# A change to a kernel

A Trainium2 kernel in raw Bass. Each change is traced through the code before it is run; then its result is given, and at the end why.

## The inputs

From the reference program:

~~~python
kernel_name = 'mk_perceiver_d1_seqx_r4_9be328'
~~~

The reference program's inputs, by name, type and shape:

~~~text
x: float32 [16, 64, 256]
ctx_1024: float32 [16, 1601, 256]
L0_xattn_Wq: float32 [256, 256]
L0_xattn_bq: float32 [256]
L0_xattn_Wk: float32 [256, 256]
L0_xattn_bk: float32 [256]
L0_xattn_Wv: float32 [256, 256]
L0_xattn_bv: float32 [256]
L0_xattn_Wo: float32 [256, 256]
L0_xattn_bo: float32 [256]
L0_attn_Wqkv: float32 [256, 768]
L0_attn_bqkv: float32 [768]
L0_attn_Wout: float32 [256, 256]
L0_attn_bout: float32 [256]
L0_ffn_wg: float32 [256, 8]
L0_ffn_W: float32 [8, 256, 256]
L0_ffn_b: float32 [8, 256]
~~~

## The kernel

This version passes the check below. Parts that the changes do not touch are left out, as marked.

~~~python
import numpy as np
import concourse.bass as bass
from concourse import mybir
from contextlib import ExitStack
P = 128
D = 256
KT = D // P
HEADS = 16
DH = D // HEADS
B = 16
SQ = 64
SK = 1601
NCH = -(-SK // P)
SKP = SK + SK % 2
LAST = SK - (NCH - 1) * P
HP = HEADS // 2
TILES = B * SQ // P
E = 8
CAP = B * SQ // E
EPS = 1e-5
VW = 66
OW = 65
NPAR = 4
NSB = 2
QSENT = 16 * 3 * 4
LANES = 4
C_ID, C_TRI, C_MASK, C_J, C_DESC, C_ROPE = 0, 128, 256, 264, 266, 274
NCONST = C_ROPE + 2 * DH
NPIECE = -(-SK // 512)
KUNITS = KT * NPIECE
VUNITS = -(-NCH // 2)
NKV = KUNITS + VUNITS
MUNITS = HP * NPIECE
NM = MUNITS + 2
KV_SLOTS = [[0, 1], [2, 3], [8, 9], [4], [5], [6], [7, 10], [11], [12], [13], [], [], [14]]
M_COUNT = [0, 0, 0, 2, 3, 3, 3, 3, 3, 4, 4, 4, 3]
M_SLOTS = [list(range(sum(M_COUNT[:k]), sum(M_COUNT[:k + 1]))) for k in range(NCH)]
PE_ORDER = "0mKm1mwWKm"
PE_FIRST = "KmR0mK1mwWKm"
DVE_ORDER = "mmpaKmKm"
DVE_FIRST = "KmmpaKmKm"
ACT_ORDER = "0K1K"
ACT_FIRST = "KR0K1K"
LOW_AT = [0, 0, 0, 0]
SHIFT_SLOT = 10
SHIFT_POS = [M_SLOTS[SHIFT_SLOT][0], NM - 1]
def q_at(hp):
    return 2 * (hp % 4) + hp // 4
def front_pos(m):
    return m + (m >= SHIFT_POS[0])
KV_POS = {u: n for n, u in enumerate(u for slot in KV_SLOTS for u in slot)}
GPS_CHUNKS = list(range(4, NCH))
DVE_CHUNKS = [k for k in range(NCH) if k not in GPS_CHUNKS]
def piece(n):
    return n * 512, min(512, SK - n * 512)
def keys_of(k):
    return k * P, (P if k < NCH - 1 else LAST)
ONES2 = float(np.array([0x3F803F80], np.uint32).view(np.float32)[0])
class Step:
    def __init__(self, i, u):
        self.i, self.u, self.par = i, u, u % 2
        self.front = i is not None or u < B
        self.attend = i is not None or 1 <= u <= B
        self.tail = i is not None or u >= 2
    def at(self, n, c):
        return n * self.u + c if self.i is None else self.i * (2 * n) + (n * self.u + c)
    def half(self, c):
        return self.u // 2 + c if self.i is None else self.i + (self.u // 2 + c)
def wait(eng, sem, step, n, c):
    if step.i is None and n * step.u + c <= 0:
        return
    assert n * step.u + c > 0
    eng.wait_ge(sem, step.at(n, c))
def run_steps(eng, emit, upto, last):
    emit(Step(None, 0))
    emit(Step(None, 1))
    with eng.Fori(0, (upto - 2) // 2) as i:
        emit(Step(i, 2))
        emit(Step(i, 3))
    for u in range(upto, last):
        emit(Step(None, u))
def last_use(k, slots_now, slots_before):
    for j in range(k - 1, -1, -1):
        if slots_now[j] == slots_now[k]:
            return j
    n = len(slots_before)
    for j in range(n - 1, -1, -1):
        if slots_before[j] == slots_now[k]:
            return j - n
    raise ValueError(k)
S_BANK = [h % NSB for h in range(2 * NCH)]
P_SLOT = [[(k + par) % NPAR for k in range(NCH)] for par in range(2)]
S_PREV = [last_use(h, S_BANK, S_BANK) for h in range(2 * NCH)]
P_PREV = [[last_use(k, P_SLOT[par], P_SLOT[1 - par]) for k in range(NCH)] for par in range(2)]
def build(nc, x, ctxT, wqT, wkT, wvT, bqk, woT, wqkv, wout, brows, wg, weT, be, consts, ones2, out):
    f32, bf16 = mybir.dt.float32, mybir.dt.bfloat16
    ALU, ACT, AX = mybir.AluOpType, mybir.ActivationFunctionType, mybir.AxisListType
    ctx = ExitStack()
    with ctx:
        def sb(name, shape, dt=f32):
            return ctx.enter_context(nc.sbuf_tensor(name, shape, dt))
        def sem(name):
            return ctx.enter_context(nc.semaphore(name))
        cst = sb("cst", [P, NCONST])
        ident, tri = cst[:, C_ID:C_ID + P], cst[:, C_TRI:C_TRI + P]
        mask8, jmask = cst[:, C_MASK:C_MASK + 8], cst[:, C_J:C_J + 2]
        desc, rope = cst[:, C_DESC:C_DESC + E], cst[:, C_ROPE:C_ROPE + 2 * DH]
        ident_bf = sb("ident_bf", [P, P], bf16)
        ones_f = sb("ones_f", [P, P])
        half_neg = sb("half_neg", [P, TILES])
        x_all = sb("x_all", [P, TILES * D])
        att_all = sb("att_all", [P, TILES * D])
# ... lines 113 to 138 left out
        qhi = [plow[0], plow[1]]
        qlo = [plow[2], plow[3]]
        qbd_hi = kstack[1][:, 0:4, :].rearrange("p a n -> p (a n)")[:, 0:B * 2 * P]\
            .rearrange("p (b t c) -> p b t c", b=B, t=KT)
        qbd_lo = kstack[1][:, 4:8, :].rearrange("p a n -> p (a n)")[:, 0:B * 2 * P]\
            .rearrange("p (b t c) -> p b t c", b=B, t=KT)
        q_dram = nc.dram_tensor("q_stacked", [B, 96, HP, P], bf16, kind="Internal").ap()
# ... lines 146 to 153 left out
        be_sb = sb("be_sb", [E, D])
        brow = sb("brow", [P, 6, D])
        we_sb = [cbuf[k][:, :, :].rearrange("p k n -> p (k n)")[:, 0:E * D] for k in range(KT)]
# ... lines 157 to 161 left out
        def carve(n):
            r = min(r for r in range(len(rooms)) if used[r] + n <= rooms[r].shape[1])
            used[r] += n
            return rooms[r][:, used[r] - n:used[r]]
        lanes = range(LANES)
# ... lines 167 to 172 left out
        vbd = [carve(2 * D).rearrange("p (b h j d) -> p b h j d", b=2, h=HP, j=2) for _ in lanes]
        rows_in = [carve(D) for _ in lanes]
        rows_T = [carve(D).rearrange("p (k n) -> p k n", k=KT) for _ in lanes]
        x_a = [carve(D) for _ in lanes]
        x_b = [carve(D) for _ in lanes]
        def lane_tiles(name, shape):
            return [sb(f"{name}_{n}", shape) for n in lanes]
        smax, ssum, srec = (lane_tiles(n, [P, HEADS]) for n in ("smax", "ssum", "srec"))
        stats, mv, ve, rs = lane_tiles("stats", [P, 6]), lane_tiles("mv", [P, 2]), lane_tiles("ve", [P, 1]), \
            lane_tiles("rs", [P, 1])
        lg, ex, eq, mask, keep, wgt = (lane_tiles(n, [P, E]) for n in ("lg", "ex", "eq", "mask", "keep", "wgt"))
        before = lane_tiles("before", [P, E])
        lmax, lneg, lsum, first, gate, spare = (lane_tiles(n, [P, 1]) for n in
                                                ("lmax", "lneg", "lsum", "first", "gate", "spare"))
        wT = lane_tiles("wT", [E, P])
        ps_kv = ctx.enter_context(nc.psum_tensor("ps_kv", [P, 2, 512], f32))
        ps_front = ctx.enter_context(nc.psum_tensor("ps_front", [P, 2, 512], f32))
        ps_score = ctx.enter_context(nc.psum_tensor("ps_score", [P, NSB, 512], f32))
        ps_out = ctx.enter_context(nc.psum_tensor("ps_out", [P, 2, 512], f32))
        bank = [[pair[:, n, :] for n in range(2)] for pair in (ps_kv, ps_front, ps_score, ps_out)]
        ld_ones = sem("ld_ones")
        ld_x, ld_c, ld_w, ld_wq, ld_b, ld_t, ld_e = (
            sem(n) for n in ("ld_x", "ld_c", "ld_w", "ld_wq", "ld_b", "ld_t", "ld_e"))
        ones_set, chain0, ve0_rdy, rs0_rdy = (sem(n) for n in ("ones_set", "chain0", "ve0_rdy", "rs0_rdy"))
        fills_set = sem("fills_set")
        h0_rdy, h0T_ps, h0T_rdy, q_ps, q_rdy, qbd_rdy, q_sent, w_rdy = (
            sem(n) for n in ("h0_rdy", "h0T_ps", "h0T_rdy", "q_ps", "q_rdy", "qbd_rdy", "q_sent", "w_rdy"))
# ... lines 200 to 210 left out
        ev = {n: sem("t_" + n) for n in (
            "att_b", "attT_ps", "attT", "o_ps", "xb", "x1", "stats1", "agg1", "var1", "rs1", "x_b",
            "h1", "h1T_ps", "h1T", "qk_ps", "qk", "v_ps", "v", "rotA", "rotB", "rot",
            "rT_ps", "rT", "kbd", "s_ps0", "s_ps1", "smax0", "smax1", "sub0", "sub1", "exp",
            "ssum", "srec", "pT_ps0", "pT_ps1", "pT", "pv_ps", "att2", "att2T_ps", "att2T",
            "w_ps", "x2", "stats2", "agg2", "var2", "rs2", "h2", "h2T_ps", "h2T",
            "lg_ps", "lg", "lmax", "lneg", "ranked", "first", "mask", "ex", "gate", "loc_ps",
            "keep", "before", "wgt", "wT_ps", "wT", "b_ps", "y0", "y", "out")}
        e_ps = [sem(f"t_e_ps{n}") for n in range(E // 2)]
        y_step = [sem(f"t_y_step{n}") for n in lanes]
        def added(group, n):
            return group * E + n
        def values(eng, group):
            return [eng.snap(group * LANES + (n + 1)) for n in lanes]
        block = ctx.enter_context(nc.Block())
        def kv_bank(step, u):
            return ps_kv[:, (KV_POS[u] + NKV * step.par) % 2, :]
        def c_high(par, k, n0, n):
            return cbuf[par][:, k, :].bitcast(bf16)[:, 2 * n0 + 1:2 * (n0 + n):2]
        def p_high(slot, c0, n):
            return prob[slot][:, :].bitcast(bf16)[:, 2 * c0 + 1:2 * (c0 + n):2]
        @block.sync
        def _(sp):
            sp.dma_start(x_all[:, :].rearrange("p (t d) -> p t d", t=TILES),
                         x.rearrange("(t p) d -> p t d", p=P)).then_inc(ld_x, 16)
            sp.dma_start(wq_sb, wqT.rearrange("(k p) n -> p k n", p=P)).then_inc(ld_wq, 16)
            sp.dma_start(cbuf[0][:, :, :], ctxT[0].rearrange("(k p) n -> p k n", p=P)).then_inc(c_loaded[0], 16)
            def steps(step):
                par = step.par
                now, nxt = step.at(1, 0), step.at(1, 2)
                wait(sp, score_done, step, 2 * NCH, -2 * NCH)
                src = q_dram[bass.ds(now, 1)] if step.i is not None else q_dram[step.u:step.u + 1]
                sp.dma_start(qstack[par][0:96, :, :], src[0]).then_inc(q_loaded, 16)
                for t in range(KT):
                    wait(sp, kv_free, step, NKV, KV_POS[NPIECE * (t + 1) - 1] + 1)
                    for r in range(4):
                        for g, src in enumerate((khigh, klow, khigh)):
                            sp.dma_start(kstack[par][32 * g:32 * g + 32, 4 * t + r, 0:SK],
                                         src[32 * r:32 * r + 32, t, 0:SK]).then_inc(k_stacked[4 * t + r], 16)
                if step.i is not None or step.u + 2 < B:
                    wait(sp, kv_done, step, NKV, NKV)
                    src = ctxT[nxt] if step.i is None else ctxT[bass.ds(nxt, 1)][0]
                    sp.dma_start(cbuf[par][:, :, :], src.rearrange("(k p) n -> p k n", p=P))\
                        .then_inc(c_loaded[par], 16)
            sp.dma_start(kstack[0][96:98, :, :].rearrange("p a n -> p (a n)").bitcast(f32), ones2).then_inc(ld_ones, 16)
            sp.wait_ge(q_ps, 4)
            sp.dma_start(cbuf[1][:, :, :], ctxT[1].rearrange("(k p) n -> p k n", p=P)).then_inc(c_loaded[1], 16)
            sp.wait_ge(qbd_rdy, 4)
            for g, parts in enumerate((qbd_hi, qbd_hi, qbd_lo)):
                for r in range(4):
                    sp.dma_start(q_dram[:, 32 * g:32 * g + 32, 2 * r:2 * r + 2, :].rearrange("b q t c -> q b (t c)"),
                                 parts[32 * r:32 * r + 32, :, :, :].rearrange("q b t c -> q b (t c)")).then_inc(q_sent, 16)
            sp.wait_ge(q_sent, QSENT)
            sp.dma_start(kstack[1][96:98, :, :].rearrange("p a n -> p (a n)").bitcast(f32), ones2).then_inc(ld_ones, 16)
            run_steps(sp, steps, B - 2, B)
            sp.wait_ge(kv_done, NKV * B)
            for k in range(KT):
                sp.dma_start(we_sb[k].rearrange("p (e n) -> p e n", e=E),
                             weT.rearrange("e (k p) n -> k p e n", p=P)[k]).then_inc(ev["out"] if k else ld_e, 16)
            with sp.Fori(0, TILES // LANES) as group:
                due = values(sp, group)
                for n in lanes:
                    row = sp.snap(group * (LANES * P) + n * P)
                    sp.wait_ge(ev["y"], due[n])
                    sp.wait_ge(ld_x, 16)
                    sp.dma_start(out[bass.ds(row, P), :], x_b[n]).then_inc(ev["out"], 16)
            sp.wait_ge(ev["out"], 16 * TILES + 16)
        @block.gpsimd
        def _(pool):
            nc.gpsimd.memset(ones_f[:, :], 1.0).then_inc(ones_set, 1)
            nc.gpsimd.memset(half_neg[:, :], -0.5).then_inc(ones_set, 1)
            pool.dma_start(cst[:, :], consts).then_inc(ld_c, 16)
            pool.dma_start(w_f[0][:, :, :], wkT.rearrange("(k p) n -> p k n", p=P)).then_inc(ld_w, 16)
            pool.dma_start(w_f[1][:, :, :], wvT.rearrange("(k p) n -> p k n", p=P)).then_inc(ld_w, 16)
            pool.dma_start(bcol[:, :, :], bqk).then_inc(ld_b, 16)
            pool.wait_ge(ones_set, 2)
            pool.wait_ge(ve0_rdy, 1)
            nc.gpsimd.tensor_tensor(rs0[:, :], ve0[:, :], half_neg[:, :], ALU.pow).then_inc(rs0_rdy, 1)
            pool.dma_start(wo_sb[:, :, :], woT.rearrange("(k p) n -> p k n", p=P)).then_inc(ld_t, 16)
            pool.dma_start(wqkv_sb[:, :, :], wqkv.rearrange("(k p) n -> p k n", p=P)).then_inc(ld_t, 16)
            pool.dma_start(wout_sb[:, :, :], wout.rearrange("(k p) n -> p k n", p=P)).then_inc(ld_t, 16)
            pool.dma_start(wg_sb[:, :, :], wg.rearrange("(k p) n -> p k n", p=P)).then_inc(ld_t, 16)
            pool.dma_start(be_sb[:, :], be).then_inc(ld_t, 16)
            pool.dma_start(brow[:, :, :].rearrange("p a n -> p (a n)"), brows.partition_broadcast(P)).then_inc(ld_t, 16)
            def low_context(par, quarter):
                for k in (quarter // 2,):
                    for a, n in (((0, 801), (801, 800))[quarter % 2],):
                        nc.gpsimd.tensor_tensor(clow[par][:, k, a:a + n], cbuf[par][:, k, a:a + n],
                                                c_high(par, k, a, n), ALU.subtract).then_inc(clow_done, 1)
            pool.wait_ge(c_loaded[0], 16)
            for quarter in range(4):
                low_context(0, quarter)
            def steps(step):
                par = step.par
                if step.i is not None or step.u + 1 < B:
                    pool.wait_ge(c_loaded[1 - par], ctx_value(step))
                    wait(pool, kv_done, step, NKV, 0)
                    for quarter in range(4):
                        if LOW_AT[quarter] == 0 or not step.attend:
                            low_context(1 - par, quarter)
                if step.attend:
                    b = 1 - par
                    for nth, k in enumerate(GPS_CHUNKS):
                        if step.i is not None or step.u + 1 < B:
                            for quarter in range(4):
                                if nth and LOW_AT[quarter] == nth:
                                    low_context(1 - par, quarter)
                        _, n = keys_of(k)
                        slot = P_SLOT[b][k]
                        wait(pool, exp_done, step, 2 * NCH, 2 * k + 2 - 2 * NCH)
                        wait(pool, pv_done, step, NCH, P_PREV[b][k] + 1 - NCH)
                        nc.gpsimd.tensor_tensor(plow[slot][0:n, :], prob[slot][0:n, :], p_high(slot, 0, HP * P)[0:n],
                                                ALU.subtract).then_inc(plow_gps, 1)
            def ctx_value(step):
                if step.i is None:
                    return 16 * ((step.u + 1) // 2 + 1)
                return step.i * 16 + 16 * ((step.u + 1) // 2 + 1)
            run_steps(pool, steps, B - 2, B + 2)
            with pool.Fori(0, TILES // LANES) as group:
                due = values(pool, group)
                for a in ("1", "2"):
                    for n in lanes:
                        pool.wait_ge(ev["var" + a], due[n])
                        nc.gpsimd.tensor_tensor(rs[n][:, :], ve[n][:, :], half_neg[:, 0:1], ALU.pow)\
                            .then_inc(ev["rs" + a], 1)
        @block.tensor
        def _(pe):
            pe.wait_ge(ld_c, 16)
# ... lines 339 to 378 left out
            def max_scores(step, m):
                par = step.par
                hp, n = divmod(m, NPIECE)
                n0, nn = piece(n)
                bank_free(step, front_pos(m))
                if n == 0:
                    wait(pe, k_stacked[hp], step, 48, 48)
                if m == 0:
                    wait(pe, q_loaded, step, 16, 16)
                nc.tensor.matmul(ps_front[:, front_pos(m) % 2, 0:nn], qstack[par][0:96, q_at(hp), :], kstack[par][0:96, hp, n0:n0 + nn],
                                 start=True, stop=True).then_inc(m_done, 1)
            def bank_free(step, pos, back=0):
                pos, back = (pos - 2, back) if pos >= 2 else (pos - 2 + NM, back + 1)
                if pos in SHIFT_POS:
                    wait(pe, shift_copied, step, 2, SHIFT_POS.index(pos) + 1 - 2 * back)
                else:
                    wait(pe, m_free, step, MUNITS, pos - (pos > SHIFT_POS[0]) + 1 - MUNITS * back)
            def shift_rows(step, half, back):
                wait(pe, shift_ready, step, 2, half + 1 - 2 * back)
                bank_free(step, SHIFT_POS[half], back)
                for j in range(4):
                    mm = nc.tensor.matmul(ps_front[96:98, SHIFT_POS[half] % 2, j * P:(j + 1) * P],
                                          mparts[:, 4 * half + j, :], ident_bf[:, :], start=True, stop=True,
                                          tile_position=(0, 96))
                mm.then_inc(shift_done, 1)
# ... lines 404 to 438 left out
                def weigh_part(k, half):
                    if k >= 2 and step.attend:
                        weigh(step, k - 2, 1, half)
                    if k < 2 and step.tail:
                        weigh(step, NCH - 2 + k, 2, half)
# ... lines 444 to 465 left out
            run_steps(pe, steps, B, B + 2)
            def transposes(dst, src, need, done, value):
                pe.wait_ge(ev[need], value)
                for j in range(src.shape[1] // P):
                    mm = nc.tensor.transpose(dst[:, j * P:(j + 1) * P], src[:, j * P:(j + 1) * P], ident)
                mm.then_inc(ev[done], 1)
            def product(dst, lhsT, rhs, done):
                for k in range(KT):
                    mm = nc.tensor.matmul(dst, lhsT[:, k, :], rhs(k), start=(k == 0), stop=(k == KT - 1))
                mm.then_inc(done, 1)
            pe.wait_ge(ld_t, 16 * 6)
            pe.wait_ge(ld_e, 16)
            pe.wait_ge(ev["out"], 16)
            pe.wait_ge(ones_set, 2)
            with pe.Fori(0, TILES // LANES) as group:
                due = values(pe, group)
                for n in lanes:
                    transposes(bank[n][0], rows_in[n], "att_b", "attT_ps", due[n])
                for n in lanes:
                    pe.wait_ge(ev["attT"], due[n])
# ... lines 486 to 522 left out
                    pe.wait_ge(ev["h2T"], due[n])
                    product(bank[n][0][:, 0:E], rows_T[n], lambda k: wg_sb[:, k, :], ev["lg_ps"])
                for n in lanes:
                    pe.wait_ge(ev["mask"], due[n])
                    pe.wait_ge(ev["before"], due[n])
                    nc.tensor.matmul(bank[n][1][:, 0:E], tri, mask[n][:, :], start=True, stop=False)
                    nc.tensor.matmul(bank[n][1][:, 0:E], ones_f[:, :], before[n][:, :], start=False, stop=True)\
                        .then_inc(ev["loc_ps"], 1)
                for n in lanes:
                    pe.wait_ge(ev["wgt"], due[n])
                    nc.tensor.transpose(bank[n][0][0:E, 0:P], wgt[n][:, :], ident).then_inc(ev["wT_ps"], 1)
                for n in lanes:
                    pe.wait_ge(ev["wT"], due[n])
                    nc.tensor.matmul(bank[n][1][:, 0:D], wT[n][:, :], be_sb[:, :], start=True, stop=True)\
                        .then_inc(ev["b_ps"], 1)
                for e2 in range(E // 2):
                    for n in lanes:
                        if e2 == 1:
                            pe.wait_ge(ev["y0"], due[n])
                        elif e2 > 1:
                            pe.wait_ge(y_step[n], added(group, 2 * (e2 - 1)))
                        product(bank[n][e2 % 2], rows_T[n], lambda k: we_sb[k][:, 2 * e2 * D:2 * (e2 + 1) * D], e_ps[e2])
        @block.scalar
        def _(act):
            for t in range(TILES):
                act.wait_ge(h0T_ps, t + 1)
                for k, hT in enumerate((h0T, h0T2)):
                    cp = nc.scalar.copy(hT[:, t * P:(t + 1) * P], ps_front[:, t % 2, k * P:(k + 1) * P])
                cp.then_inc(h0T_rdy, 1)
            def high_part(step, u):
                par = step.par
                wait(act, kv_done, step, NKV, KV_POS[u] + 1)
                if u < KUNITS:
                    t, n = divmod(u, NPIECE)
                    n0, nn = piece(n)
                    if n == 0:
                        for r in range(4):
                            wait(act, k_stacked[4 * t + r], step, 48, 0)
                    nc.scalar.activation(khigh[:, t, n0:n0 + nn], kv_bank(step, u)[:, 0:nn], ACT.Identity,
                                         bias=bcol[:, 1, t:t + 1]).then_inc(high_done, 1)
                else:
                    c0 = 2 * (u - KUNITS)
                    nch = min(2, NCH - c0)
                    rows = P if c0 + nch < NCH else LAST
                    if u == KUNITS:
                        wait(act, pv_done, step, NCH, -NCH)
                    nc.scalar.copy(vstack[par][0:rows, c0:c0 + nch, :, 0:32],
                                   kv_bank(step, u)[0:rows, 0:nch * D].rearrange("p (c h d) -> p c h d", c=nch, h=HP))\
                        .then_inc(high_done, 1)
            def exponentials(step, h):
                k, e = divmod(h, 2)
                b = 1 - step.par
                _, nn = keys_of(k)
                slot = P_SLOT[b][k]
                wait(act, score_done, step, 2 * NCH, h + 1 - 2 * NCH)
                if e == 0:
                    wait(act, pv_done, step, NCH, P_PREV[b][k] + 1 - NCH)
                nc.scalar.activation(prob[slot][0:nn, e * 512:e * 512 + 512], ps_score[0:nn, S_BANK[h], :], ACT.Exp)\
                    .then_inc(exp_done, 1)
            def copy_shift(step, half, back):
                wait(act, shift_done, step, 2, half + 1 - 2 * back)
                nc.scalar.copy(qstack[(step.par + back) % 2][96:98, half::2, :],
                               ps_front[96:98, SHIFT_POS[half] % 2, :].rearrange("p (h c) -> p h c", h=4))\
                    .then_inc(shift_copied, 1)
# ... lines 587 to 602 left out
            def evacuate(dst, src, need, done, value):
                act.wait_ge(ev[need], value)
                nc.scalar.copy(dst, src).then_inc(ev[done], 1)
            def transposed(src_bank, name, due):
                for n in lanes:
                    evacuate(flat3(rows_T[n]), bank[n][src_bank][:, 0:D], name + "T_ps", name + "T", due[n])
            with act.Fori(0, TILES // LANES) as group:
# ... lines 610 to 614 left out
                for n in lanes:
                    for g in range(2):
                        act.wait_ge(ev[f"sub{g}"], due[n])
                        e = nc.scalar.activation(sc[n][:, g, :], sc[n][:, g, :], ACT.Exp)
                    e.then_inc(ev["exp"], 1)
                for n in lanes:
                    for g in range(2):
                        act.wait_ge(ev[f"pT_ps{g}"], due[n])
                        cp = nc.scalar.copy(flat3(pT[n])[:, g * 512:(g + 1) * 512], bank[n][g])
                    cp.then_inc(ev["pT"], 1)
                transposed(1, "att2", due)
                transposed(1, "h2", due)
                for n in lanes:
                    act.wait_ge(ev["lneg"], due[n])
                    nc.scalar.activation(ex[n][:, :], lg[n][:, :], ACT.Exp, bias=lneg[n][:, :], accum_out=lsum[n][:, :])\
                        .then_inc(ev["ex"], 1)
                for n in lanes:
                    evacuate(wT[n][:, :], bank[n][0][0:E, 0:P], "wT_ps", "wT", due[n])
        @block.vector
        def _(dve):
            count = [0]
            def link(ins):
                count[0] += 1
                ins.then_inc(chain0, 1)
                dve.wait_ge(chain0, count[0])
            for p in range(2):
                nc.vector.memset(vstack[p][:, :, :, 64:66], 1.0).then_inc(fills_set, 1)
            dve.wait_ge(ld_x, 16)
            for t in range(TILES):
# ... lines 644 to 672 left out
            link(last)
            for o in range(KT):
                last = nc.vector.tensor_copy(qhi[o][:, :], qT[o][:, :])
            link(last)
            for o in range(KT):
                last = nc.vector.tensor_tensor(qlo[o][:, :], qT[o][:, :], qhi[o][:, :], ALU.subtract)
            link(last)
            for o in range(KT):
                for src, dst in ((qhi[o], qbd_hi), (qlo[o], qbd_lo)):
                    for j in range(2):
                        last = nc.vector.tensor_scalar(dst[:, :, o, j * SQ:(j + 1) * SQ],
                                                       src[:, :].rearrange("p (b q) -> p b q", b=B), jmask[:, j:j + 1], None,
                                                       ALU.mult)
                    last.then_inc(qbd_rdy, 1)
            nc.vector.memset(before[0][:, :], 0.0).then_inc(ev["before"], 1)
            def low_prob(step, k):
                b = 1 - step.par
                _, nn = keys_of(k)
                slot = P_SLOT[b][k]
                wait(dve, exp_done, step, 2 * NCH, 2 * k + 2 - 2 * NCH)
                wait(dve, pv_done, step, NCH, P_PREV[b][k] + 1 - NCH)
                nc.vector.tensor_tensor(plow[slot][0:nn, :], prob[slot][0:nn, :], p_high(slot, 0, HP * P)[0:nn],
                                        ALU.subtract).then_inc(plow_dve, 1)
            def low_part(step, u):
                par = step.par
# ... lines 698 to 714 left out
            def maximum(step, m):
                hp, n = divmod(m, NPIECE)
                _, nn = piece(n)
                wait(dve, m_done, step, MUNITS, m + 1)
                nc.vector.reduce_max(maxes[:, hp, n:n + 1], ps_front[:, front_pos(m) % 2, 0:nn], AX.X).then_inc(m_free, 1)
                if m % (MUNITS // 2) == MUNITS // 2 - 1:
                    shift(step, m // (MUNITS // 2))
            def shift(step, half):
                hps = slice(4 * half, 4 * half + 4)
                wait(dve, m_free, step, MUNITS, (half + 1) * (MUNITS // 2))
                if half == 0:
                    wait(dve, shift_done, step, 2, 0)
                nc.vector.tensor_reduce(negmax[:, hps], maxes[:, hps, :], AX.X, ALU.max, negate=True).then_inc(max_done, 1)
                wait(dve, max_done, step, 4, 2 * half + 1)
                nc.vector.tensor_copy(mparts[:, hps, 0], negmax[:, hps]).then_inc(max_done, 1)
                wait(dve, max_done, step, 4, 2 * half + 2)
                nc.vector.tensor_tensor(mparts[:, hps, 1], negmax[:, hps], mparts[:, hps, 0], ALU.subtract)\
                    .then_inc(shift_ready, 1)
# ... lines 733 to 759 left out
            run_steps(dve, steps, B, B + 2)
            def tt(out_, a, b, op, done, value, need=()):
                for name in need:
                    dve.wait_ge(ev[name], value)
                nc.vector.tensor_tensor(out_, a, b, op).then_inc(ev[done], 1)
            def normalise(a, src_ev, due, group):
                for n in lanes:
                    dve.wait_ge(ev[src_ev], due[n])
                    nc.vector.bn_stats(stats[n][:, :], x_a[n]).then_inc(ev["stats" + a], 1)
                for n in lanes:
                    dve.wait_ge(ev["stats" + a], due[n])
                    nc.vector.tensor_copy(spare[n][:, :], x_a[n][:, 0:1])
                    nc.vector.bn_aggr(mv[n][:, :], stats[n][:, :]).then_inc(ev["agg" + a], 1)
                for n in lanes:
                    dve.wait_ge(ev["agg" + a], due[n])
                    nc.vector.tensor_scalar_add(ve[n][:, :], mv[n][:, 1:2], EPS).then_inc(ev["var" + a], 1)
                if a == "1":
                    dve.wait_ge(ev["out"], group * (16 * LANES) + 16)
                    for n in lanes:
                        tt(x_b[n], x_a[n], brow[:, 5, :], ALU.add, "x_b", due[n])
                for n in lanes:
                    dve.wait_ge(ev["rs" + a], due[n])
                    nc.vector.tensor_scalar(rows_in[n], x_a[n], mv[n][:, 0:1], rs[n][:, :], ALU.subtract, ALU.mult)\
                        .then_inc(ev["h" + a], 1)
            heads = lambda a: a.rearrange("p (h d) -> p h d", d=DH)
            by_key = lambda a: a.rearrange("p (h k) -> p h k", h=8)
            dve.wait_ge(ld_t, 16 * 6)
            dve.wait_ge(att_done, 2 * B)
            for n in lanes:
                nc.vector.memset(vbd[n][:, :, :, :, :], 0.0).then_inc(fills_set, 1)
            dve.wait_ge(fills_set, 2 + LANES)
            with dve.Fori(0, TILES // LANES) as group:
                due = values(dve, group)
                for n in lanes:
                    col = dve.snap(group * (LANES * D) + n * D)
                    tt(rows_in[n], att_all[:, bass.ds(col, D)], brow[:, 0, :], ALU.add, "att_b", due[n])
                    tt(x_a[n], x_all[:, bass.ds(col, D)], brow[:, 1, :], ALU.add, "xb", due[n])
                for n in lanes:
                    tt(x_a[n], bank[n][1][:, 0:D], x_a[n], ALU.add, "x1", due[n], ("xb", "o_ps"))
                normalise("1", "x1", due, group)
                for n in lanes:
                    tt(qk[n], bank[n][0], brow[:, 2:4, :].rearrange("p a n -> p (a n)"), ALU.add, "qk", due[n], ("qk_ps",))
                for n in lanes:
                    qh, rh = heads(qk[n]), heads(rot[n])
                    tt(rh[:, :, 0:8], qh[:, :, 0:8], qh[:, :, 1:DH:2], ALU.subtract, "rotA", due[n], ("qk",))
                    tt(rh[:, :, 8:DH], qh[:, :, 8:DH], qh[:, :, 0:DH:2], ALU.add, "rotB", due[n])
                for n in lanes:
                    dve.wait_ge(ev["rotA"], due[n])
                    dve.wait_ge(ev["rotB"], due[n])
                    for a in range(2):
                        part = heads(rot[n][:, a * D:(a + 1) * D])
                        tab = rope[:, a * DH:(a + 1) * DH].unsqueeze(1).to_broadcast([P, HEADS, DH])
                        last = nc.vector.tensor_tensor(part, part, tab, ALU.mult)
                    last.then_inc(ev["rot"], 1)
                for n in lanes:
                    dve.wait_ge(ev["v_ps"], due[n])
                    for b in range(2):
                        rows = slice(64 * b, 64 * b + 64)
                        for j in range(2):
                            vin = bank[n][1][rows, 0:D].rearrange("p (h j d) -> p h j d", h=HP, j=2)[:, :, j, :]
                            bin_ = brow[rows, 4, :].rearrange("p (h j d) -> p h j d", h=HP, j=2)[:, :, j, :]
                            last = nc.vector.tensor_tensor(vbd[n][64 * j:64 * j + 64, b, :, j, :], vin, bin_, ALU.add)
                    last.then_inc(ev["v"], 1)
                for n in lanes:
                    dve.wait_ge(ev["rT"], due[n])
# ... lines 825 to 849 left out
                       ALU.mult, "att2", due[n], ("srec", "pv_ps"))
                for n in lanes:
                    tt(x_a[n], bank[n][0][:, 0:D], x_b[n], ALU.add, "x2", due[n], ("x_b", "w_ps"))
                normalise("2", "x2", due, group)
                for n in lanes:
                    dve.wait_ge(ev["lg_ps"], due[n])
                    nc.vector.tensor_copy(lg[n][:, :], bank[n][0][:, 0:E]).then_inc(ev["lg"], 1)
                for n in lanes:
                    dve.wait_ge(ev["lg"], due[n])
                    nc.vector.reduce_max(lmax[n][:, :], lg[n][:, :], AX.X).then_inc(ev["lmax"], 1)
                for n in lanes:
                    dve.wait_ge(ev["lmax"], due[n])
# ... lines 862 to 867 left out
                for n in lanes:
                    dve.wait_ge(ev["first"], due[n])
                    nc.vector.tensor_scalar(mask[n][:, :], desc, first[n][:, :], None, ALU.is_equal).then_inc(ev["mask"], 1)
                for n in lanes:
                    if n == LANES - 1:
# ... lines 873 to 877 left out
                    nc.vector.reciprocal(gate[n][:, :], lsum[n][:, :]).then_inc(ev["gate"], 1)
                for n in lanes:
                    dve.wait_ge(ev["loc_ps"], due[n])
                    nc.vector.scalar_tensor_tensor(keep[n][:, :], bank[n][1][:, 0:E], float(CAP), mask[n][:, :], ALU.is_lt,
                                                   ALU.mult).then_inc(ev["keep"], 1)
                for n in lanes:
                    dve.wait_ge(ev["keep"], due[n])
                    dve.wait_ge(ev["gate"], due[n])
                    nc.vector.tensor_scalar(wgt[n][:, :], keep[n][:, :], gate[n][:, :], None, ALU.mult)\
                        .then_inc(ev["wgt"], 1)
                for n in lanes:
                    tt(x_b[n], bank[n][1][:, 0:D], x_a[n], ALU.add, "y0", due[n], ("b_ps",))
                for e in range(E):
                    for n in lanes:
                        if e % 2 == 0:
                            dve.wait_ge(e_ps[e // 2], due[n])
                        if e == 0:
                            dve.wait_ge(ev["y0"], due[n])
                        else:
                            dve.wait_ge(y_step[n], added(group, e))
                        nc.vector.scalar_tensor_tensor(x_b[n], bank[n][e // 2 % 2][:, (e % 2) * D:(e % 2 + 1) * D],
                                                       wgt[n][:, e:e + 1], x_b[n], ALU.mult, ALU.add)\
                            .then_inc(y_step[n], 1)
                for n in lanes:
                    dve.wait_ge(y_step[n], added(group, E))
                    nc.vector.tensor_copy(spare[n][:, :], x_b[n][:, 0:1]).then_inc(ev["y"], 1)
_INS = ["x", "ctxT", "wqT", "wkT", "wvT", "bqk", "woT", "wqkv", "wout", "brows", "wg", "weT", "be", "consts", "ones2"]
def shape_constants():
# ... lines 906 to 918 left out
def kernel(**inputs):
# ... lines 920 to 939 left out
    for name in _INS:
        v = _np.ascontiguousarray(arrays[name])
        ins[f"in_{name}"] = v
        args.append(nc.dram_tensor(f"in_{name}", v.shape, _mybir.dt.from_np(v.dtype), kind="ExternalInput").ap())
    args.append(nc.dram_tensor("out_0", (B * SQ, D), _mybir.dt.float32, kind="ExternalOutput").ap())
# ... lines 945 to 948 left out
~~~

## The check

Each version is built for the chip and then run in the instruction-level simulator with its race detector on. The run must end, and the outputs must be finite and agree with the reference within bounds. A version can fail by a data race, a semaphore race, a deadlock, NaN or inf, wrong values, a read of memory that it has not written, or a refusal by the build. The simulator fills memory that was never written with NaN and refuses most reads of bytes that still belong to an earlier tile.

## Change 1, to the kernel above

~~~diff
--- before.py
+++ after.py
@@ -37,7 +37,7 @@
 M_SLOTS = [list(range(sum(M_COUNT[:k]), sum(M_COUNT[:k + 1]))) for k in range(NCH)]
 PE_ORDER = "0mKm1mwWKm"
 PE_FIRST = "KmR0mK1mwWKm"
-DVE_ORDER = "mmpaKmKm"
+DVE_ORDER = "mpammKmK"
 DVE_FIRST = "KmmpaKmKm"
 ACT_ORDER = "0K1K"
 ACT_FIRST = "KR0K1K"
@@ -190,7 +190,7 @@
         ps_score = ctx.enter_context(nc.psum_tensor("ps_score", [P, NSB, 512], f32))
         ps_out = ctx.enter_context(nc.psum_tensor("ps_out", [P, 2, 512], f32))
         bank = [[pair[:, n, :] for n in range(2)] for pair in (ps_kv, ps_front, ps_score, ps_out)]
-        ld_ones = sem("ld_ones")
+        ld_ones, qhi_rdy, qbd_hi_rdy = sem("ld_ones"), sem("qhi_rdy"), sem("qbd_hi_rdy")
         ld_x, ld_c, ld_w, ld_wq, ld_b, ld_t, ld_e = (
             sem(n) for n in ("ld_x", "ld_c", "ld_w", "ld_wq", "ld_b", "ld_t", "ld_e"))
         ones_set, chain0, ve0_rdy, rs0_rdy = (sem(n) for n in ("ones_set", "chain0", "ve0_rdy", "rs0_rdy"))
@@ -220,8 +220,11 @@
         y_step = [sem(f"t_y_step{n}") for n in lanes]
         def added(group, n):
             return group * E + n
-        def values(eng, group):
-            return [eng.snap(group * LANES + (n + 1)) for n in lanes]
+        locations = lambda n: bank[n][1][:, 0:E]
+        weights_T = lambda n: bank[n][1][0:E, P:2 * P]
+        biases = lambda n: bank[n][1][:, D:2 * D]
+        def values(eng, group, ahead=0):
+            return [eng.snap(group * LANES + (n + 1 + ahead)) for n in lanes]
         block = ctx.enter_context(nc.Block())
         def kv_bank(step, u):
             return ps_kv[:, (KV_POS[u] + NKV * step.par) % 2, :]
@@ -255,7 +258,8 @@
             sp.dma_start(kstack[0][96:98, :, :].rearrange("p a n -> p (a n)").bitcast(f32), ones2).then_inc(ld_ones, 16)
             sp.wait_ge(q_ps, 4)
             sp.dma_start(cbuf[1][:, :, :], ctxT[1].rearrange("(k p) n -> p k n", p=P)).then_inc(c_loaded[1], 16)
-            sp.wait_ge(qbd_rdy, 4)
+            sp.wait_ge(qbd_hi_rdy, 2)
+            sp.wait_ge(qbd_rdy, 2)
             for g, parts in enumerate((qbd_hi, qbd_hi, qbd_lo)):
                 for r in range(4):
                     sp.dma_start(q_dram[:, 32 * g:32 * g + 32, 2 * r:2 * r + 2, :].rearrange("b q t c -> q b (t c)"),
@@ -326,13 +330,26 @@
                     return 16 * ((step.u + 1) // 2 + 1)
                 return step.i * 16 + 16 * ((step.u + 1) // 2 + 1)
             run_steps(pool, steps, B - 2, B + 2)
+            def inverse_root(n, a, due):
+                pool.wait_ge(ev["var" + a], due[n])
+                nc.gpsimd.tensor_tensor(rs[n][:, :], ve[n][:, :], half_neg[:, 0:1], ALU.pow).then_inc(ev["rs" + a], 1)
+            pool.wait_ge(ld_t, 16 * 6)
             with pool.Fori(0, TILES // LANES) as group:
                 due = values(pool, group)
-                for a in ("1", "2"):
-                    for n in lanes:
-                        pool.wait_ge(ev["var" + a], due[n])
-                        nc.gpsimd.tensor_tensor(rs[n][:, :], ve[n][:, :], half_neg[:, 0:1], ALU.pow)\
-                            .then_inc(ev["rs" + a], 1)
+                for n in lanes:
+                    pool.wait_ge(ev["y0"], due[n])
+                    col = pool.snap(group * (LANES * D) + n * D)
+                    nc.gpsimd.tensor_tensor(rows_in[n], att_all[:, bass.ds(col, D)], brow[:, 0, :], ALU.add)\
+                        .then_inc(ev["att_b"], 1)
+                    nc.gpsimd.tensor_tensor(x_a[n], x_all[:, bass.ds(col, D)], brow[:, 1, :], ALU.add).then_inc(ev["xb"], 1)
+                for n in lanes:
+                    inverse_root(n, "1", due)
+                pool.wait_ge(ev["out"], group * (16 * LANES) + 16)
+                for n in lanes:
+                    pool.wait_ge(ev["x1"], due[n])
+                    nc.gpsimd.tensor_tensor(x_b[n], x_a[n], brow[:, 5, :], ALU.add).then_inc(ev["x_b"], 1)
+                for n in lanes:
+                    inverse_root(n, "2", due)
         @block.tensor
         def _(pe):
             pe.wait_ge(ld_c, 16)
@@ -473,12 +490,15 @@
                 for k in range(KT):
                     mm = nc.tensor.matmul(dst, lhsT[:, k, :], rhs(k), start=(k == 0), stop=(k == KT - 1))
                 mm.then_inc(done, 1)
+            def experts(n, pair):
+                product(bank[n][pair % 2], rows_T[n], lambda k: we_sb[k][:, 2 * pair * D:2 * (pair + 1) * D], e_ps[pair])
             pe.wait_ge(ld_t, 16 * 6)
             pe.wait_ge(ld_e, 16)
             pe.wait_ge(ev["out"], 16)
             pe.wait_ge(ones_set, 2)
             with pe.Fori(0, TILES // LANES) as group:
                 due = values(pe, group)
+                y0_due = values(pe, group, LANES)
                 for n in lanes:
                     transposes(bank[n][0], rows_in[n], "att_b", "attT_ps", due[n])
                 for n in lanes:
@@ -523,25 +543,29 @@
                     pe.wait_ge(ev["h2T"], due[n])
                     product(bank[n][0][:, 0:E], rows_T[n], lambda k: wg_sb[:, k, :], ev["lg_ps"])
                 for n in lanes:
+                    pe.wait_ge(ev["lg"], due[n])
+                    experts(n, 0)
+                for n in lanes:
                     pe.wait_ge(ev["mask"], due[n])
                     pe.wait_ge(ev["before"], due[n])
-                    nc.tensor.matmul(bank[n][1][:, 0:E], tri, mask[n][:, :], start=True, stop=False)
-                    nc.tensor.matmul(bank[n][1][:, 0:E], ones_f[:, :], before[n][:, :], start=False, stop=True)\
+                    nc.tensor.matmul(locations(n), tri, mask[n][:, :], start=True, stop=False)
+                    nc.tensor.matmul(locations(n), ones_f[:, :], before[n][:, :], start=False, stop=True)\
                         .then_inc(ev["loc_ps"], 1)
                 for n in lanes:
                     pe.wait_ge(ev["wgt"], due[n])
-                    nc.tensor.transpose(bank[n][0][0:E, 0:P], wgt[n][:, :], ident).then_inc(ev["wT_ps"], 1)
+                    nc.tensor.transpose(weights_T(n), wgt[n][:, :], ident).then_inc(ev["wT_ps"], 1)
                 for n in lanes:
                     pe.wait_ge(ev["wT"], due[n])
-                    nc.tensor.matmul(bank[n][1][:, 0:D], wT[n][:, :], be_sb[:, :], start=True, stop=True)\
-                        .then_inc(ev["b_ps"], 1)
-                for e2 in range(E // 2):
+                    nc.tensor.matmul(biases(n), wT[n][:, :], be_sb[:, :], start=True, stop=True).then_inc(ev["b_ps"], 1)
+                for pair in range(1, E // 2):
                     for n in lanes:
-                        if e2 == 1:
-                            pe.wait_ge(ev["y0"], due[n])
-                        elif e2 > 1:
-                            pe.wait_ge(y_step[n], added(group, 2 * (e2 - 1)))
-                        product(bank[n][e2 % 2], rows_T[n], lambda k: we_sb[k][:, 2 * e2 * D:2 * (e2 + 1) * D], e_ps[e2])
+                        if pair == 1:
+                            pe.wait_ge(ev["y0"], y0_due[n])
+                        else:
+                            pe.wait_ge(y_step[n], added(group, 2 * (pair - 1)))
+                        experts(n, pair)
+                for n in lanes:
+                    pe.wait_ge(y_step[n], added(group, E))
         @block.scalar
         def _(act):
             for t in range(TILES):
@@ -549,6 +573,13 @@
                 for k, hT in enumerate((h0T, h0T2)):
                     cp = nc.scalar.copy(hT[:, t * P:(t + 1) * P], ps_front[:, t % 2, k * P:(k + 1) * P])
                 cp.then_inc(h0T_rdy, 1)
+            act.wait_ge(qhi_rdy, 1)
+            for o in range(KT):
+                for j in range(2):
+                    cp = nc.scalar.activation(qbd_hi[:, :, o, j * SQ:(j + 1) * SQ],
+                                              qhi[o][:, :].rearrange("p (b q) -> p b q", b=B), ACT.Copy,
+                                              scale=jmask[:, j:j + 1])
+                cp.then_inc(qbd_hi_rdy, 1)
             def high_part(step, u):
                 par = step.par
                 wait(act, kv_done, step, NKV, KV_POS[u] + 1)
@@ -629,7 +660,7 @@
                     nc.scalar.activation(ex[n][:, :], lg[n][:, :], ACT.Exp, bias=lneg[n][:, :], accum_out=lsum[n][:, :])\
                         .then_inc(ev["ex"], 1)
                 for n in lanes:
-                    evacuate(wT[n][:, :], bank[n][0][0:E, 0:P], "wT_ps", "wT", due[n])
+                    evacuate(wT[n][:, :], weights_T(n), "wT_ps", "wT", due[n])
         @block.vector
         def _(dve):
             count = [0]
@@ -673,17 +704,17 @@
             link(last)
             for o in range(KT):
                 last = nc.vector.tensor_copy(qhi[o][:, :], qT[o][:, :])
-            link(last)
+            last.then_inc(qhi_rdy, 1)
+            dve.wait_ge(qhi_rdy, 1)
             for o in range(KT):
                 last = nc.vector.tensor_tensor(qlo[o][:, :], qT[o][:, :], qhi[o][:, :], ALU.subtract)
             link(last)
             for o in range(KT):
-                for src, dst in ((qhi[o], qbd_hi), (qlo[o], qbd_lo)):
-                    for j in range(2):
-                        last = nc.vector.tensor_scalar(dst[:, :, o, j * SQ:(j + 1) * SQ],
-                                                       src[:, :].rearrange("p (b q) -> p b q", b=B), jmask[:, j:j + 1], None,
-                                                       ALU.mult)
-                    last.then_inc(qbd_rdy, 1)
+                for j in range(2):
+                    last = nc.vector.tensor_scalar(qbd_lo[:, :, o, j * SQ:(j + 1) * SQ],
+                                                   qlo[o][:, :].rearrange("p (b q) -> p b q", b=B), jmask[:, j:j + 1], None,
+                                                   ALU.mult)
+                last.then_inc(qbd_rdy, 1)
             nc.vector.memset(before[0][:, :], 0.0).then_inc(ev["before"], 1)
             def low_prob(step, k):
                 b = 1 - step.par
@@ -762,48 +793,39 @@
                 for name in need:
                     dve.wait_ge(ev[name], value)
                 nc.vector.tensor_tensor(out_, a, b, op).then_inc(ev[done], 1)
-            def normalise(a, src_ev, due, group):
-                for n in lanes:
-                    dve.wait_ge(ev[src_ev], due[n])
-                    nc.vector.bn_stats(stats[n][:, :], x_a[n]).then_inc(ev["stats" + a], 1)
-                for n in lanes:
-                    dve.wait_ge(ev["stats" + a], due[n])
-                    nc.vector.tensor_copy(spare[n][:, :], x_a[n][:, 0:1])
-                    nc.vector.bn_aggr(mv[n][:, :], stats[n][:, :]).then_inc(ev["agg" + a], 1)
-                for n in lanes:
-                    dve.wait_ge(ev["agg" + a], due[n])
-                    nc.vector.tensor_scalar_add(ve[n][:, :], mv[n][:, 1:2], EPS).then_inc(ev["var" + a], 1)
-                if a == "1":
-                    dve.wait_ge(ev["out"], group * (16 * LANES) + 16)
-                    for n in lanes:
-                        tt(x_b[n], x_a[n], brow[:, 5, :], ALU.add, "x_b", due[n])
-                for n in lanes:
-                    dve.wait_ge(ev["rs" + a], due[n])
-                    nc.vector.tensor_scalar(rows_in[n], x_a[n], mv[n][:, 0:1], rs[n][:, :], ALU.subtract, ALU.mult)\
-                        .then_inc(ev["h" + a], 1)
+            def moments(n, a, src_ev, due):
+                dve.wait_ge(ev[src_ev], due[n])
+                nc.vector.bn_stats(stats[n][:, :], x_a[n]).then_inc(ev["stats" + a], 1)
+                dve.wait_ge(ev["stats" + a], due[n])
+                nc.vector.tensor_copy(spare[n][:, :], x_a[n][:, 0:1])
+                nc.vector.bn_aggr(mv[n][:, :], stats[n][:, :]).then_inc(ev["agg" + a], 1)
+                dve.wait_ge(ev["agg" + a], due[n])
+                nc.vector.tensor_scalar_add(ve[n][:, :], mv[n][:, 1:2], EPS).then_inc(ev["var" + a], 1)
+            def normalised(n, a, due):
+                dve.wait_ge(ev["rs" + a], due[n])
+                nc.vector.tensor_scalar(rows_in[n], x_a[n], mv[n][:, 0:1], rs[n][:, :], ALU.subtract, ALU.mult)\
+                    .then_inc(ev["h" + a], 1)
             heads = lambda a: a.rearrange("p (h d) -> p h d", d=DH)
             by_key = lambda a: a.rearrange("p (h k) -> p h k", h=8)
             dve.wait_ge(ld_t, 16 * 6)
             dve.wait_ge(att_done, 2 * B)
             for n in lanes:
-                nc.vector.memset(vbd[n][:, :, :, :, :], 0.0).then_inc(fills_set, 1)
-            dve.wait_ge(fills_set, 2 + LANES)
+                nc.vector.memset(vbd[n][:, :, :, :, :], 0.0).then_inc(ev["y0"], 1)
+            dve.wait_ge(ev["y0"], LANES)
             with dve.Fori(0, TILES // LANES) as group:
                 due = values(dve, group)
-                for n in lanes:
-                    col = dve.snap(group * (LANES * D) + n * D)
-                    tt(rows_in[n], att_all[:, bass.ds(col, D)], brow[:, 0, :], ALU.add, "att_b", due[n])
-                    tt(x_a[n], x_all[:, bass.ds(col, D)], brow[:, 1, :], ALU.add, "xb", due[n])
+                y0_due = values(dve, group, LANES)
                 for n in lanes:
                     tt(x_a[n], bank[n][1][:, 0:D], x_a[n], ALU.add, "x1", due[n], ("xb", "o_ps"))
-                normalise("1", "x1", due, group)
+                    moments(n, "1", "x1", due)
+                    if n:
+                        normalised(n - 1, "1", due)
+                normalised(LANES - 1, "1", due)
                 for n in lanes:
                     tt(qk[n], bank[n][0], brow[:, 2:4, :].rearrange("p a n -> p (a n)"), ALU.add, "qk", due[n], ("qk_ps",))
-                for n in lanes:
                     qh, rh = heads(qk[n]), heads(rot[n])
                     tt(rh[:, :, 0:8], qh[:, :, 0:8], qh[:, :, 1:DH:2], ALU.subtract, "rotA", due[n], ("qk",))
                     tt(rh[:, :, 8:DH], qh[:, :, 8:DH], qh[:, :, 0:DH:2], ALU.add, "rotB", due[n])
-                for n in lanes:
                     dve.wait_ge(ev["rotA"], due[n])
                     dve.wait_ge(ev["rotB"], due[n])
                     for a in range(2):
@@ -811,7 +833,6 @@
                         tab = rope[:, a * DH:(a + 1) * DH].unsqueeze(1).to_broadcast([P, HEADS, DH])
                         last = nc.vector.tensor_tensor(part, part, tab, ALU.mult)
                     last.then_inc(ev["rot"], 1)
-                for n in lanes:
                     dve.wait_ge(ev["v_ps"], due[n])
                     for b in range(2):
                         rows = slice(64 * b, 64 * b + 64)
@@ -850,7 +871,10 @@
                        ALU.mult, "att2", due[n], ("srec", "pv_ps"))
                 for n in lanes:
                     tt(x_a[n], bank[n][0][:, 0:D], x_b[n], ALU.add, "x2", due[n], ("x_b", "w_ps"))
-                normalise("2", "x2", due, group)
+                    moments(n, "2", "x2", due)
+                    if n:
+                        normalised(n - 1, "2", due)
+                normalised(LANES - 1, "2", due)
                 for n in lanes:
                     dve.wait_ge(ev["lg_ps"], due[n])
                     nc.vector.tensor_copy(lg[n][:, :], bank[n][0][:, 0:E]).then_inc(ev["lg"], 1)
@@ -878,7 +902,7 @@
                     nc.vector.reciprocal(gate[n][:, :], lsum[n][:, :]).then_inc(ev["gate"], 1)
                 for n in lanes:
                     dve.wait_ge(ev["loc_ps"], due[n])
-                    nc.vector.scalar_tensor_tensor(keep[n][:, :], bank[n][1][:, 0:E], float(CAP), mask[n][:, :], ALU.is_lt,
+                    nc.vector.scalar_tensor_tensor(keep[n][:, :], locations(n), float(CAP), mask[n][:, :], ALU.is_lt,
                                                    ALU.mult).then_inc(ev["keep"], 1)
                 for n in lanes:
                     dve.wait_ge(ev["keep"], due[n])
@@ -886,13 +910,13 @@
                     nc.vector.tensor_scalar(wgt[n][:, :], keep[n][:, :], gate[n][:, :], None, ALU.mult)\
                         .then_inc(ev["wgt"], 1)
                 for n in lanes:
-                    tt(x_b[n], bank[n][1][:, 0:D], x_a[n], ALU.add, "y0", due[n], ("b_ps",))
+                    tt(x_b[n], biases(n), x_a[n], ALU.add, "y0", due[n], ("b_ps",))
                 for e in range(E):
                     for n in lanes:
                         if e % 2 == 0:
                             dve.wait_ge(e_ps[e // 2], due[n])
                         if e == 0:
-                            dve.wait_ge(ev["y0"], due[n])
+                            dve.wait_ge(ev["y0"], y0_due[n])
                         else:
                             dve.wait_ge(y_step[n], added(group, e))
                         nc.vector.scalar_tensor_tensor(x_b[n], bank[n][e // 2 % 2][:, (e % 2) * D:(e % 2 + 1) * D],
~~~

### Trace

1. The hunks, in order:
- `DVE_ORDER` becomes `"mpammKmK"`. It sets the vector engine's slot order and touches `ps_front`, `ps_kv` and `m_free`.
- New semaphores `qhi_rdy` and `qbd_hi_rdy`.
- `locations`, `weights_T` and `biases` name columns 0:8, 128:256 and 256:512 of `bank[n][1]`. `values` gains `ahead`.
- SP waits `qbd_hi_rdy` 2 and `qbd_rdy` 2 in place of `qbd_rdy` 4.
- GpSimd takes over `att_b`, `xb` and `x_b`, adds a `ld_t` wait, and gates on `y0` and `out`.
- PE runs expert pair 0 early, uses the new columns, and ends each group on `y_step`.
- ACT builds `qbd_hi`, and evacuates `weights_T(n)`.
- DVE builds only `qbd_lo`, its `vbd` memsets raise `y0`, and its normalise and rotary loops are fused per lane.

2. `DVE_ORDER`: can `p` or `a` ahead of the second `m` close a cycle? Both strings hold four `m`, two `K`, one `p` and one `a`. PE runs `"0mKm1mwWKm"`.
- `p` needs `exp_done` for both halves, so it needs PE's `1`, which follows PE's second `m`.
- That `m` needs `bank_free` of position minus two, the last position of an earlier slot, or a shift position that ACT copies.
- `DVE_CHUNKS` is 0 to 3 and `M_COUNT` is 0, 0, 0, 2 there. In slot 3, positions 0 and 1 need, for their bank, only the previous step's last positions. No edge returns to the blocked `p`.

3. Later slots: DVE's first `K` now follows its third `m`.
- PE's third `m` follows its first `K`, which needs the kv bank from two units back.
- For `KV_SLOTS[6] = [7, 10]` the positions are 9 and 10, so they need 7 and 8, released in earlier slots. For `[0, 1]` the previous step's last units serve.
- DVE's fourth `m` now precedes its second `K`. PE's fourth `m` follows PE's second `K`, which does not need that DVE `K`.
- The bodies of `steps`, `low_part` and `weigh` are partly left out. The printed waits give no cycle.

4. Prologue: does ACT read a finished `qhi`? The second `tensor_copy` raises `qhi_rdy`, and the Trainium skill gives VectorE a strict FIFO, with a flush between its operations. The increment therefore covers both copies.
- `jmask` lies in `cst`. PE waits `ld_c`, and ACT already waits on PE's `h0T_ps`, so the load is ordered.
- The operand `[P,16,64]` matches `qbd_hi[:, :, o, j*64:...]`. `scale=jmask[:, j:j+1]` is a per-partition scale, which the ScalarE page of the Trainium skill allows, and the bias stays the default. The output is bf16 in SBUF, so the PSUM write rule is not involved.

5. Counts: ACT raises `qbd_hi_rdy` once per `o`, reaching 2. DVE raises `qbd_rdy` once per `o`, also 2. SP waits for both before sending either half.
- `qhi` is `plow[0]` and `plow[1]`, overwritten later by `low_prob` or GpSimd. Both wait on `exp_done`, raised by ACT after its `qbd_hi` work in the same FIFO.
- ACT blocks on `qhi_rdy` only after all `h0T` copies, so PE can reach `q_ps`. That edge is open.

6. `y0` arithmetic. Four `vbd` memsets bring it to 4, after `dve.wait_ge(att_done, 2 * B)`.
- Group 0: GpSimd waits 1, 2, 3, 4. DVE's results raise it to 5 to 8, and `y0_due` for lanes 0 to 3 is 5 to 8.
- Group 1: GpSimd waits 5 to 8, one per finished lane of group 0. `y0_due` is 9 to 12.
- TILES is 8, so group 1 is the last and no wait exceeds 12. Only DVE increments `y0`, so no other increment can meet a wait.

7. Can GpSimd write `rows_in` or `x_a` too early? In group 0 the carved rooms are released by the same `att_done` that preceded the old DVE writes, and `y0` carries that order. It also carries `att_all` and `ld_x`.
- In group 1, `y0` for lane n follows DVE's read of `x_a[n]`. The h2 transpose that read `rows_in[n]` precedes `h2T`, `lg_ps`, `mask` and `b_ps`.
- `brow` is covered by `pool.wait_ge(ld_t, 16 * 6)`, and all six loads sit earlier on that queue. Operands are SBUF fp32, so no PSUM reaches GpSimd.

8. `x_b`: GpSimd waits `out` at 16 for group 0 and 80 for group 1. 16 comes from the k = 1 weight load, and 64 from four stores.
- The stores follow `y`, after DVE's last `x_b` use. DVE then needs `x_b` in x2, whose write of `x_a` therefore follows GpSimd's read.
- GpSimd reads `x_a` after `x1`, while DVE only reads it.

9. Deadlock in the fused normalise: DVE does moments 0, moments 1, then normalised 0. GpSimd issues `rs1` for lane 0 after `var1` lane 0, needing nothing later. The last `normalised(LANES - 1, ...)` needs only `var1` lane 3. GpSimd reaches `x_b` after all four roots, and `x1` already stands. The second pass is the same, with `x_b` done before `x2`.

10. Fused rotary loop: lane 0 now waits `v_ps` before lane 1's `qk`. If PE held all `rT` transposes ahead of the `v` products, this would block. Those PE lines (486 to 522) are left out. No printed line makes `v` depend on `rot`, and the `ev` tuple lists `v_ps` and `v` ahead of `rT_ps`. This stays a small residue.

11. PSUM in the tail. Pair 0 fills `bank[n][0]` after `lg`, so the router columns have been copied. `rows_T[n]` still holds h2.
- `bank[n][1]` then takes location, transpose and bias in turn. The transpose waits `wgt`, after `keep` read the locations; the bias waits `wT`, after ACT's copy. The same-bank accesses are serial.
- Each `start=True` clears accumulation bits only after the earlier group has closed, so no open sum is lost.
- Pair 1 overwrites `bank[n][1]` only after `y0_due`. Pair 2 waits `y_step` 2, pair 3 waits 4, plus 8 per group. These match DVE's finished reads of two experts per bank.

12. Group wraparound: GpSimd may raise `att_b` for group 1 while DVE still reads the expert banks. PE's closing `y_step` waits at `added(group, E)`, 8 then 16, hold back the transposes. ACT's overwrite of `rows_T` follows `attT_ps`, so it is held too. Group 1's `x_a` is untouched by the expert sums, which use `x_b`, `wgt` and PSUM.

13. Weighing: no fault appears in the printed lines. The riskiest new access is GpSimd's early `rows_in`/`x_a` write for the next group, closed by `pool.wait_ge(ev["y0"], due[n])`. The unseen `v_ps` order and slot bodies leave some doubt. The forecast is a pass.

Verdict before the run: it passes the check (chance of passing: 81 in 100).

### Result

The version passed the check.

## Why change 1 passed

A near version failed with a data race:

~~~text
PsumBankConflict: PSUM bank conflict (core 0): PE WRITE(ps_kv) and the earlier DVE READ(ps_kv) both use PSUM bank 0, partitions 0-31, and nothing orders them: the earlier instruction is DVE instruction #1215 and engine PE is only synchronized with DVE instructions through #1214.
[cut]
~~~

From that version to this one:

~~~diff
--- before.py
+++ after.py
@@ -565,4 +565,6 @@
                             pe.wait_ge(y_step[n], added(group, 2 * (pair - 1)))
                         experts(n, pair)
+                for n in lanes:
+                    pe.wait_ge(y_step[n], added(group, E))
         @block.scalar
         def _(act):
~~~

The easiest place to break is the group boundary. Before the change, DVE itself raised `att_b`, behind its own expert reads, so PE's `transposes(bank[n][0], rows_in[n], "att_b", ...)` could not start early. Now GpSimd raises `att_b` once `ev["y0"]` stands, and `y0` comes before the expert loop.

PE's last wait inside the pair loop is `added(group, 2 * (pair - 1))`, which at pair 3 gives 4 and covers experts 0 to 3. Experts 4 and 5 are still to be read from `bank[n][0]`. The added loop `pe.wait_ge(y_step[n], added(group, E))` waits for 8, then 16, so all eight reads of a lane are done before PE goes on.

The near version lacks exactly that loop. Its message names a PE write and a DVE read of `ps_kv` in PSUM bank 0, which is `bank[0][0]`. DVE order is expert by expert, lane by lane, so #1214 is likely expert 3 of lane 3 and #1215 expert 4 of lane 0; the PE write is likely lane 0's transpose in the next group. The rule is the message's: two engines in one bank and the same partitions need an order. The PSUM page of the Trainium skill reports such collisions as a hardware error.

The trace in hindsight. The forecast was right. Step 12 decided it: it saw that GpSimd may raise `att_b` while DVE still reads the expert banks, and closed this with PE's waits for 8 and 16. The near run confirms that nothing else closes it. Steps 2 and 3 rested on the partly left-out `steps`, and step 10 on left-out PE lines. The pass settles, for the simulator, the open doubts there: no cycle comes from `DVE_ORDER` or from waiting on `v_ps` inside the fused rotary loop.

To carry over. When a producer moves to another engine, list what its old engine's order implied for the consumer; here `att_b` had also told PE that DVE's expert reads of the PSUM bank were over, and an explicit wait had to replace it.
